# Layer-1 softplus, router exponential and combine-weight split rescheduled around the shared-expert loop

A Trainium2 kernel in raw Bass, reviewed for correctness before it was run.

## The reference

~~~python
import numpy as np
import jax
import jax.numpy as jnp
def _softmax(x, axis=-1):
    return jax.nn.softmax(x, axis=axis)
def _gelu(x):
    return jax.nn.gelu(x, approximate=True)
def _silu(x):
    return jax.nn.silu(x)
def _sigmoid(x):
    return jax.nn.sigmoid(x)
def _layernorm(x, axis=-1, eps=1e-05):
    m = jnp.mean(x, axis=axis, keepdims=True)
    v = jnp.var(x, axis=axis, keepdims=True)
    return (x - m) / jnp.sqrt(v + eps)
def _scatter_add(tgt, idx, src, axis=0):
    return tgt.at[idx].add(src)
def _segment_sum(src, seg, n):
    return jax.ops.segment_sum(src, seg, n)
kernel_name = 'mk_prb_d2_jaxref_r8_6e8930'
def setup_inputs(seed: int=0):
    np.random.seed(seed)
    _w = jnp.asarray
    def _L0_attn_setup():
        import jax, jax.numpy as jnp
        import numpy as np
        from jax import lax
        B, S, D = (4, 512, 128)
        EPS = 1e-06
        def gate_loop_operator(k, v, q, a):
            def binary_operator(e_i, e_j):
                a_i, kv_i = e_i
                a_j, kv_j = e_j
                return (a_j * a_i, a_j * kv_i + kv_j)
            kv = (k * v).astype(jnp.complex64)
            _, y = lax.associative_scan(binary_operator, (a, kv), axis=1)
            return q * jnp.real(y)
        key = jax.random.key(seed)
        ks = jax.random.split(key, 8)
        std = 0.01
        return {'x': jax.random.normal(ks[0], (B, S, D), dtype=jnp.float32), 'wq': jax.random.normal(ks[1], (D, D), dtype=jnp.float32) * std, 'wk': jax.random.normal(ks[2], (D, D), dtype=jnp.float32) * std, 'wv': jax.random.normal(ks[3], (D, D), dtype=jnp.float32) * std, 'wa': jax.random.normal(ks[4], (D, 2 * D), dtype=jnp.float32) * std, 'wg': jax.random.normal(ks[5], (D, D), dtype=jnp.float32) * std, 'wo': jax.random.normal(ks[6], (D, D), dtype=jnp.float32) * std, 'rms_scale': jnp.ones((D,), dtype=jnp.float32)}
    _L0_attn_in = _L0_attn_setup()
    def _L0_ffn_setup():
        import jax, jax.numpy as jnp
        import numpy as np
        TOP_K = 2
        key = jax.random.key(seed)
        k1, k2, k3, k4 = jax.random.split(key, 4)
        B, S, H, F, E = (2, 256, 128, 352, 8)
        hidden_states = jax.random.normal(k1, (B, S, H), dtype=jnp.float32)
        wqkv = jax.random.normal(k2, (3 * E, H), dtype=jnp.float32) * 0.02
        w1 = jax.random.normal(k3, (E, 2 * F, H), dtype=jnp.float32) * 0.02
        w2 = jax.random.normal(k4, (E, H, F), dtype=jnp.float32) * 0.02
        return {'hidden_states': hidden_states, 'wqkv': wqkv, 'w1': w1, 'w2': w2}
    _L0_ffn_in = _L0_ffn_setup()
    def _L1_attn_setup():
        import jax, jax.numpy as jnp
        import numpy as np
        B, T, H, N = (4, 256, 128, 16)
        DT_MIN, DT_MAX = (0.001, 0.1)
        A_INIT_MIN, A_INIT_MAX = (0.5, 2.0)
        def _inv_softplus(x):
            return x + jnp.log(-jnp.expm1(-x))
        def _reference_tuple_inner(x, A_log, B_mat, C_mat, D_vec, W_dt, b_dt):
            u = x
            A = -jnp.exp(A_log)
            dt = jax.nn.softplus(jnp.einsum('bth,gh->btg', u, W_dt) + b_dt)
            state0 = jnp.zeros((u.shape[0], A_log.shape[0], A_log.shape[1]), dtype=u.dtype)
            def step(state, inp):
                dt_t, u_t = inp
                dtA = dt_t[..., None]
                A_bar = jnp.exp(dtA * A)
                state = A_bar * state + dtA * B_mat * u_t[..., None]
                y_t = jnp.einsum('bhn,hn->bh', state, C_mat) + D_vec * u_t
                return (state, y_t)
            state_final, ys = jax.lax.scan(step, state0, (dt.transpose(1, 0, 2), u.transpose(1, 0, 2)))
            out = ys.transpose(1, 0, 2)
            return (out, state_final)
        key = jax.random.key(seed)
        kx, ka, kb, kc, kw, kdt = jax.random.split(key, 6)
        x = jax.random.normal(kx, (B, T, H), dtype=jnp.float32)
        A_log = jax.random.uniform(ka, (H, N), minval=np.log(A_INIT_MIN), maxval=np.log(A_INIT_MAX), dtype=jnp.float32)
        B_mat = 0.02 * jax.random.normal(kb, (H, N), dtype=jnp.float32)
        C_mat = 0.02 * jax.random.normal(kc, (H, N), dtype=jnp.float32)
        D_vec = jnp.ones((H,), dtype=jnp.float32)
        W_dt = 0.02 * jax.random.normal(kw, (H, H), dtype=jnp.float32)
        b_dt = _inv_softplus(jax.random.uniform(kdt, (H,), minval=DT_MIN, maxval=DT_MAX, dtype=jnp.float32))
        return {'x': x, 'A_log': A_log, 'B_mat': B_mat, 'C_mat': C_mat, 'D_vec': D_vec, 'W_dt': W_dt, 'b_dt': b_dt}
    _L1_attn_in = _L1_attn_setup()
    def _L1_ffn_setup():
        import jax, jax.numpy as jnp
        import numpy as np
        B, S, D = (4, 64, 128)
        E, K, H = (64, 8, 32)
        ES, HS = (2, 256)
        key = jax.random.key(seed)
        ks = jax.random.split(key, 8)
        scale = 0.02
        rn = lambda k, shape, s: jax.random.normal(k, shape, jnp.float32) * s
        return {'x': rn(ks[0], (B, S, D), 1.0), 'router_w': rn(ks[1], (D, E), scale), 'router_b': jnp.zeros((E,), jnp.float32), 'w1': rn(ks[2], (E, D, H), scale), 'b1': jnp.zeros((E, H), jnp.float32), 'w2': rn(ks[3], (E, H, D), scale), 'b2': jnp.zeros((E, D), jnp.float32), 'sw1': rn(ks[4], (ES, D, HS), scale), 'sb1': jnp.zeros((ES, HS), jnp.float32), 'sw2': rn(ks[5], (ES, HS, D), scale), 'sb2': jnp.zeros((ES, D), jnp.float32)}
    _L1_ffn_in = _L1_ffn_setup()
    _d = {'L0_attn_x': _L0_attn_in['x'], 'L0_attn_wq': _L0_attn_in['wq'], 'L0_attn_wk': _L0_attn_in['wk'], 'L0_attn_wv': _L0_attn_in['wv'], 'L0_attn_wa': _L0_attn_in['wa'], 'L0_attn_wg': _L0_attn_in['wg'], 'L0_attn_wo': _L0_attn_in['wo'], 'L0_attn_rms_scale': _L0_attn_in['rms_scale'], 'L0_ffn_wqkv': _L0_ffn_in['wqkv'], 'L0_ffn_w1': _L0_ffn_in['w1'], 'L0_ffn_w2': _L0_ffn_in['w2'], 'L1_attn_A_log': _L1_attn_in['A_log'], 'L1_attn_B_mat': _L1_attn_in['B_mat'], 'L1_attn_C_mat': _L1_attn_in['C_mat'], 'L1_attn_D_vec': _L1_attn_in['D_vec'], 'L1_attn_W_dt': _L1_attn_in['W_dt'], 'L1_attn_b_dt': _L1_attn_in['b_dt'], 'L1_ffn_router_w': _L1_ffn_in['router_w'], 'L1_ffn_router_b': _L1_ffn_in['router_b'], 'L1_ffn_w1': _L1_ffn_in['w1'], 'L1_ffn_b1': _L1_ffn_in['b1'], 'L1_ffn_w2': _L1_ffn_in['w2'], 'L1_ffn_b2': _L1_ffn_in['b2'], 'L1_ffn_sw1': _L1_ffn_in['sw1'], 'L1_ffn_sb1': _L1_ffn_in['sb1'], 'L1_ffn_sw2': _L1_ffn_in['sw2'], 'L1_ffn_sb2': _L1_ffn_in['sb2']}
    _x0 = _d['L0_attn_x']
    _d['L0_attn_x'] = jax.random.normal(jax.random.fold_in(jax.random.key(seed), 1), (4, 512, 128), dtype=_x0.dtype)
    del _x0
    return _d
def reference(L0_attn_x, L0_attn_wq, L0_attn_wk, L0_attn_wv, L0_attn_wa, L0_attn_wg, L0_attn_wo, L0_attn_rms_scale, L0_ffn_wqkv, L0_ffn_w1, L0_ffn_w2, L1_attn_A_log, L1_attn_B_mat, L1_attn_C_mat, L1_attn_D_vec, L1_attn_W_dt, L1_attn_b_dt, L1_ffn_router_w, L1_ffn_router_b, L1_ffn_w1, L1_ffn_b1, L1_ffn_w2, L1_ffn_b2, L1_ffn_sw1, L1_ffn_sb1, L1_ffn_sw2, L1_ffn_sb2):
    def _L0_attn_ref(x, wq, wk, wv, wa, wg, wo, rms_scale):
        import jax, jax.numpy as jnp
        import numpy as np
        from jax import lax
        B, S, D = (4, 512, 128)
        EPS = 1e-06
        def gate_loop_operator(k, v, q, a):
            def binary_operator(e_i, e_j):
                a_i, kv_i = e_i
                a_j, kv_j = e_j
                return (a_j * a_i, a_j * kv_i + kv_j)
            kv = (k * v).astype(jnp.complex64)
            _, y = lax.associative_scan(binary_operator, (a, kv), axis=1)
            return q * jnp.real(y)
        xn = x * lax.rsqrt(jnp.mean(x * x, axis=-1, keepdims=True) + EPS) * rms_scale
        q = xn @ wq
        k = xn @ wk
        v = xn @ wv
        a = xn @ wa
        g = xn @ wg
        a_r, a_i = jnp.split(a, 2, axis=-1)
        a_c = lax.complex(a_r, a_i)
        magnitude = jax.nn.sigmoid(jnp.abs(a_c))
        phase = jnp.angle(a_c)
        a_c = magnitude * jnp.exp(1j * phase)
        y = gate_loop_operator(k, v, q, a_c)
        y = y * jax.nn.silu(g)
        return y @ wo
    def _L0_ffn_ref(hidden_states, wqkv, w1, w2):
        import jax, jax.numpy as jnp
        import numpy as np
        TOP_K = 2
        b, s, h = hidden_states.shape
        E = w1.shape[0]
        mixed = hidden_states @ wqkv.T
        q, k, v = jnp.split(mixed, 3, axis=-1)
        q = q.astype(jnp.float32)
        k = k.astype(jnp.float32)
        v = v.astype(jnp.float32)
        attn = jax.nn.softmax(q[..., :, None] * k[..., None, :], axis=-1)
        logits = jnp.einsum('bsej,bsj->bse', attn, v).reshape(-1, E)
        top_logits, idx = jax.lax.top_k(logits, TOP_K)
        scores = jax.nn.softmax(top_logits.astype(jnp.float32), axis=-1).astype(hidden_states.dtype)
        N = b * s
        x = hidden_states.reshape(N, h)
        token_ids = jnp.repeat(jnp.arange(N), TOP_K)
        expert_ids = idx.reshape(-1)
        x_rep = x[token_ids]
        out = jnp.zeros_like(x_rep)
        for e in range(E):
            h1 = x_rep @ w1[e].T
            a, g = jnp.split(h1, 2, axis=-1)
            he = jax.nn.silu(a) * g @ w2[e].T
            out = out + jnp.where((expert_ids == e)[:, None], he, jnp.zeros((), out.dtype))
        out = out * scores.reshape(-1, 1)
        combined = out.reshape(N, TOP_K, h).sum(axis=1)
        return combined.reshape(b, s, h)
    def _L1_attn_ref(x, A_log, B_mat, C_mat, D_vec, W_dt, b_dt):
        import jax, jax.numpy as jnp
        import numpy as np
        B, T, H, N = (4, 256, 128, 16)
        DT_MIN, DT_MAX = (0.001, 0.1)
        A_INIT_MIN, A_INIT_MAX = (0.5, 2.0)
        def _inv_softplus(x):
            return x + jnp.log(-jnp.expm1(-x))
        def _reference_tuple_inner(x, A_log, B_mat, C_mat, D_vec, W_dt, b_dt):
            u = x
            A = -jnp.exp(A_log)
            dt = jax.nn.softplus(jnp.einsum('bth,gh->btg', u, W_dt) + b_dt)
            state0 = jnp.zeros((u.shape[0], A_log.shape[0], A_log.shape[1]), dtype=u.dtype)
            def step(state, inp):
                dt_t, u_t = inp
                dtA = dt_t[..., None]
                A_bar = jnp.exp(dtA * A)
                state = A_bar * state + dtA * B_mat * u_t[..., None]
                y_t = jnp.einsum('bhn,hn->bh', state, C_mat) + D_vec * u_t
                return (state, y_t)
            state_final, ys = jax.lax.scan(step, state0, (dt.transpose(1, 0, 2), u.transpose(1, 0, 2)))
            out = ys.transpose(1, 0, 2)
            return (out, state_final)
        return _reference_tuple_inner(x, A_log, B_mat, C_mat, D_vec, W_dt, b_dt)[0]
    def _L1_ffn_ref(x, router_w, router_b, w1, b1, w2, b2, sw1, sb1, sw2, sb2):
        import jax, jax.numpy as jnp
        import numpy as np
        B, S, D = (4, 64, 128)
        E, K, H = (64, 8, 32)
        ES, HS = (2, 256)
        b_, s_, d_ = x.shape
        xf = x.reshape(-1, d_)
        probs = jax.nn.softmax(xf @ router_w + router_b, axis=-1)
        tw, ti = jax.lax.top_k(probs, K)
        tw = tw / jnp.sum(tw, axis=-1, keepdims=True)
        def body(acc, p):
            W1, B1, W2, B2, e = p
            h = jax.nn.silu(xf @ W1 + B1) @ W2 + B2
            cw = jnp.sum(jnp.where(ti == e, tw, 0.0), axis=-1)
            return (acc + cw[:, None] * h, None)
        routed, _ = jax.lax.scan(body, jnp.zeros_like(xf), (w1, b1, w2, b2, jnp.arange(w1.shape[0])))
        def shared_mlp(W1, B1, W2, B2):
            return jax.nn.silu(xf @ W1 + B1) @ W2 + B2
        shared = jnp.sum(jax.vmap(shared_mlp)(sw1, sb1, sw2, sb2), axis=0)
        return (routed + shared).reshape(b_, s_, d_)
    x = L0_attn_x
    xn = _layernorm(x, axis=-1)
    x = x + _L0_attn_ref(xn, L0_attn_wq, L0_attn_wk, L0_attn_wv, L0_attn_wa, L0_attn_wg, L0_attn_wo, L0_attn_rms_scale) + _L0_ffn_ref(xn, L0_ffn_wqkv, L0_ffn_w1, L0_ffn_w2)
    xn = _layernorm(x, axis=-1)
    x = x + _L1_attn_ref(xn, L1_attn_A_log, L1_attn_B_mat, L1_attn_C_mat, L1_attn_D_vec, L1_attn_W_dt, L1_attn_b_dt) + _L1_ffn_ref(xn, L1_ffn_router_w, L1_ffn_router_b, L1_ffn_w1, L1_ffn_b1, L1_ffn_w2, L1_ffn_b2, L1_ffn_sw1, L1_ffn_sb1, L1_ffn_sw2, L1_ffn_sb2)
    return x
_drawn_inputs = setup_inputs
def setup_inputs(seed=0):
    import zlib
    import numpy as np
    out = dict(_drawn_inputs(seed))
    spreads = {'L0_attn_rms_scale': (1.0, 0.6),
     'L1_attn_D_vec': (1.0, 0.2),
     'L1_ffn_router_b': (0.0, 0.586),
     'L1_ffn_b1': (0.0, 0.8),
     'L1_ffn_b2': (0.0, 0.442),
     'L1_ffn_sb1': (0.0, 1.916),
     'L1_ffn_sb2': (0.0, 0.334)}
    factors = {'L0_attn_wq': 8.0,
     'L0_attn_wk': 8.0,
     'L0_attn_wv': 8.0,
     'L0_attn_wa': 8.0,
     'L0_attn_wg': 8.0,
     'L0_attn_wo': 8.0,
     'L0_ffn_wqkv': 8.0,
     'L0_ffn_w1': 8.0,
     'L0_ffn_w2': 8.0,
     'L1_attn_A_log': 8.0,
     'L1_attn_B_mat': 64.0,
     'L1_attn_C_mat': 64.0,
     'L1_attn_W_dt': 64.0,
     'L1_attn_b_dt': 64.0,
     'L1_ffn_router_w': 3.553,
     'L1_ffn_w1': 8.0,
     'L1_ffn_w2': 8.0,
     'L1_ffn_sw1': 5.927}
    for name, (base, spread) in spreads.items():
        noise = np.random.default_rng([zlib.crc32(name.encode()), seed]).standard_normal(out[name].shape)
        drawn = base * np.exp(spread * noise) if base else spread * noise
        out[name] = jnp.asarray(drawn.astype(out[name].dtype))
    for name, factor in factors.items():
        out[name] = (out[name] * factor).astype(out[name].dtype)
    return out
~~~

## The kernel before

This version passed the check below.

Parts that the change does not touch are left out, as marked.

~~~python
import math
from contextlib import ExitStack
import concourse.bass as bass
from concourse import mybir
ALU = mybir.AluOpType
ACT = mybir.ActivationFunctionType
AX = mybir.AxisListType.X
F32 = mybir.dt.float32
F32R = mybir.dt.float32r
BF16 = mybir.dt.bfloat16
P = 128
TB = 512
ROUND_TURN = 1.5 * 2.0 ** 10
ROUND_INT = 1.5 * 2.0 ** 23
V_RMS, V_D, V_BDT, V_SB2, V_SB1, V_B1 = 0, 1, 2, 3, 5, 9
N_VEC = 25
class Chain:
    def __init__(self, eng, sem, at=0):
        self.eng, self.sem, self.base, self.n = eng, sem, at, 0
    def __call__(self, ins):
        ins.then_inc(self.sem, 1)
        self.n += 1
# ... lines 23 to 25 left out
def program(nc, x, wq, wk, wv, wa, wg, wo, rms_scale, wqkv, w1, w2, A_log, B_mat, C_mat, D_vec, W_dt, b_dt,
            router_w, router_b, rw1, rb1, rw2, rb2, sw1, sb1, sw2, sb2, out):
    NB, T, D = x.shape
    NTOK = NB * T
    NT = NTOK // P
    TPB = TB // P
    E0, F2, _ = w1.shape
    F = F2 // 2
    FT = [(s, min(P, F - s)) for s in range(0, F, P)]
    NF = len(FT)
    E1, _, H1 = rw1.shape
    GE = P // H1
    NG = E1 // GE
    NS = A_log.shape[1]
    ES, _, HS = sw1.shape
    NSH = ES * HS // P
    LN_EPS, RMS_EPS = 1e-5, 1e-6
    TOPK = 2
# ... lines 44 to 48 left out
    with ExitStack() as ctx:
        def sb(name, shape, dt=F32):
            return ctx.enter_context(nc.sbuf_tensor(name, shape, dt))
        def sem(name):
            return ctx.enter_context(nc.semaphore(name))
# ... lines 54 to 91 left out
        qkv = sb("qkv", [P, NT, 3 * E0])
        pair = sb("pair", [P, NT, E0 * E0])
        pair2 = sb("pair2", [P, NT, E0 * E0])
        rsm = sb("rsm", [P, 4, NT, E0])
# ... lines 96 to 109 left out
        y_t = xn_tok[:].rearrange("p a b -> p (a b)")
        dt_t = sb("dt_t", [P, NTOK])
        win_t = sb("win_t", [P, NTOK])
        cw_b2 = sb("cw_b2", [E1, 2, TB])
# ... lines 114 to 119 left out
        psum = ctx.enter_context(nc.psum_tensor("psum", [P, 8, TB], F32))
        ps = [psum[:, n, :] for n in range(8)]
        x_in = [sem(f"x_in{b}") for b in range(NB)]
        turn_in, proj_in, late_in = sem("turn_in"), sem("proj_in"), sem("late_in")
        e_in = [sem(f"e_in{j}") for j in range(2)]
        g_in = [sem(f"g_in{j}") for j in range(2)]
        g_w2_in = [sem(f"g_w2_in{j}") for j in range(2)]
        dve_own, act_own, pool_own = sem("dve_own"), sem("act_own"), sem("pool_own")
        out_done = sem("out_done")
        consts_ready = sem("consts_ready")
        var_ready, root_ready, rms_ready = sem("var_ready"), sem("root_ready"), sem("rms_ready")
        tok_ready = sem("tok_ready")
        small_turned, small_hi, small_copied = sem("small_turned"), sem("small_hi"), sem("small_copied")
        weights_split = sem("weights_split")
        turned, hi_ready, lo_ready = sem("turned"), sem("hi_ready"), sem("lo_ready")
        qkv_t_made, qkv_t_copied = sem("qkv_t_made"), sem("qkv_t_copied")
        qkv_made, qkv_copied = sem("qkv_made"), sem("qkv_copied")
        r0_arg, r0_exp = sem("r0_arg"), sem("r0_exp")
        e_turned, e_copied, e_split, w2_ready = sem("e_turned"), sem("e_copied"), sem("e_split"), sem("w2_ready")
        a_made, g_made, silu_done, gated = sem("a_made"), sem("g_made"), sem("silu_done"), sem("gated")
        o_made, o_added = sem("o_made"), sem("o_added")
        att_pe, att_act, att_dve, att_pool = sem("att_pe"), sem("att_act"), sem("att_dve"), sem("att_pool")
        dt_made, dt_left, sp_exp, sp_log = sem("dt_made"), sem("dt_left"), sem("sp_exp"), sem("sp_log")
        sp_poly, win_ready = sem("sp_poly"), sem("win_ready")
        lg_made, lg_biased = sem("lg_made"), sem("lg_biased")
        logits_made, r1_arg, r1_exp = sem("logits_made"), sem("r1_arg"), sem("r1_exp")
        cw_ready, cw_turned, cw_copied, cw_split = sem("cw_ready"), sem("cw_turned"), sem("cw_copied"), sem("cw_split")
        sh_made, sh_silu, sh_used, b2_used = sem("sh_made"), sem("sh_silu"), sem("sh_used"), sem("b2_used")
        g_split, h_made, cwx_made = sem("g_split"), sem("h_made"), sem("cwx_made")
        tanh_done, c1_done, hid_done, g_out = sem("tanh_done"), sem("c1_done"), sem("hid_done"), sem("g_out")
        decay_ready, scanned, weighted, y_added = sem("decay_ready"), sem("scanned"), sem("weighted"), sem("y_added")
        y_done, sum_ready, sum_turned, x2_ready = (
            sem("y_done"), sem("sum_ready"), sem("sum_turned"), sem("x2_ready"))
        def product(pe, acc, w_hi, w_lo, m_hi, m_lo):
            pe.matmul(acc, w_hi, m_hi, start=True, stop=False)
            pe.matmul(acc, w_lo, m_hi, start=False, stop=False)
            return pe.matmul(acc, w_hi, m_lo, start=False, stop=True)
        def blk(buf, b):
            return buf[:, b * TB:(b + 1) * TB]
        act_passed, pool_passed = sem("act_passed"), sem("pool_passed")
        NBLK = NB
        EPI = 2
        STEPS = EPI * NBLK * NF
        OUTS = EPI * NBLK
        N_ATT_PE, N_ATT_ACT, N_ATT_DVE, N_ATT_POOL = 7, 16, 25, 4
        CW_STEPS = (3, 4, 7, 8)
        GPI = 2
        GSTEPS = GPI * NBLK
        hid_ring = [hid[:, r, 0, :] for r in range(2)]
        c1_ring = [hid[:, r, 1, :] for r in range(2)]
        RING = 4
        decay_ring = [at[n] for n in ("k", "kv", "m2", "mag")]
        state_ring = [at[n] for n in ("ar", "ai", "decay", "theta")]
        term_ring = [at[n] for n in ("sq", "neg", "q", "s0")]
        softplus_bufs = [[at[n] for n in names] for names in (
            ("s0", "s1", "q"), ("m2", "decay", "mag"), ("k", "kv", "ar"), ("ai", "neg", "sq"))]
        A = {n: a[:, :] for n, a in at.items()}
        qkv_t = hid[:, :, :, :].rearrange("p a b t -> p (a b t)")[0:3 * E0, :]
        block = ctx.enter_context(nc.Block())
        @block.sync
        def _(sp):
            def load_expert(e, j):
                for half in range(2):
                    r0 = half * F
                    sp.dma_start(e_raw1[j][:, half * NF:half * NF + 2, :],
                                 w1[e, r0:r0 + 2 * P, :].rearrange("... (c p) d -> ... p c d", p=P)
                                 ).then_inc(e_in[j], 16)
                    sp.dma_start(e_raw1[j][0:FT[2][1], half * NF + 2, :],
                                 w1[e, r0 + 2 * P:r0 + F, :]).then_inc(e_in[j], 16)
                sp.dma_start(e_raw2[j][:, :], w2[e, :, :]).then_inc(e_in[j], 16)
            def load_group(g, j):
                load_group_w1(g, j)
                load_group_w2(g, j)
            def load_group_w1(g, j):
                sp.dma_start(g_raw1[j][:, :, :], rw1[bass.ds(g * GE, GE), :, :].rearrange("e d h -> d e h")
                             ).then_inc(g_in[j], 16)
            def load_group_w2(g, j):
                sp.dma_start(g_w2[j][:, :], rw2[bass.ds(g * GE, GE), :, :].rearrange("e h d -> (e h) d")
                             ).then_inc(g_w2_in[j], 16)
            for b in range(NB):
                sp.dma_start(res[:, b * TPB:(b + 1) * TPB, :], x_v[:, b * TPB:(b + 1) * TPB, :]).then_inc(x_in[b], 16)
            sp.dma_start(turn_raw[0:3 * E0, 0, :], wqkv).then_inc(turn_in, 16)
            sp.dma_start(turn_raw[:, 1, :], W_dt).then_inc(turn_in, 16)
            sp.dma_start(vec_raw[V_RMS:V_RMS + 1, :], row(rms_scale)).then_inc(turn_in, 16)
            sp.dma_start(vec_raw[V_D:V_D + 1, :], row(D_vec)).then_inc(turn_in, 16)
            sp.dma_start(vec_raw[V_BDT:V_BDT + 1, :], row(b_dt)).then_inc(turn_in, 16)
            sp.dma_start(vec_raw[V_SB2:V_SB2 + ES, :], sb2).then_inc(turn_in, 16)
            sp.dma_start(vec_raw[V_SB1:V_SB1 + NSH, :], sb1.rearrange("e (c h) -> (e c) h", h=P)
# ... lines 208 to 210 left out
            load_expert(0, 0)
            for n, w in enumerate((wk, wv, None, None, wg, wq)):
                if w is not None:
                    sp.dma_start(proj_raw[:, n, :], w).then_inc(proj_in, 16)
            sp.dma_start(proj_raw[:, 2:4, :], wa.rearrange("d (c h) -> d c h", h=P)).then_inc(proj_in, 16)
# ... lines 216 to 243 left out
        def _(pool):
# ... lines 245 to 279 left out
            pool.nop().then_inc(weights_split, 1)
            def split_group(j):
                split(g_raw1[j][:, :, :].rearrange("p e h -> p (e h)"), g_hi[j][:, :], g_lo[j][:, :])
                own(pool.tensor_copy(sel_now[j][:, :], sel[:, j * P:(j + 1) * P]))
                pool.nop().then_inc(g_split, 1)
            for j in range(GPI):
                pool.wait_ge(g_in[j], 16)
                split_group(j)
            n0 = own.n
            def turn(i, last):
                nonlocal own
                own = Chain(pool, pool_own, i * 3 * EPI + n0)
                def attend(out, a, b, op):
                    pool.nop().then_inc(pool_passed, 1)
                    pool.tensor_tensor(out, a, b, op).then_inc(att_pool, 1)
                def dve_step(n):
                    pool.wait_ge(att_dve, i * N_ATT_DVE + 1 + n)
                def next_expert(j):
                    pool.wait_ge(e_copied, i * 2 * EPI + 2 * EPI + 2 * j + 1)
                    pool.wait_ge(g_made, i * STEPS + (j + 1) * NBLK * NF)
                    pool.nop().then_inc(pool_passed, 1)
                    expert_w1(j)
                    pool.wait_ge(e_copied, i * 2 * EPI + 2 * EPI + 2 * j + 2)
                    pool.wait_ge(o_made, i * OUTS + (j + 1) * NBLK + 2)
                    pool.nop().then_inc(pool_passed, 1)
                    expert_w2(j)
                pool.wait_ge(att_act, i * N_ATT_ACT + 1 + 9)
                attend(A["q"], A["q"], A["sq"], ALU.mult)
                dve_step(12)
                attend(A["ai"], A["theta"], A["ar"], ALU.subtract)
                if not last:
                    next_expert(0)
                dve_step(18)
                attend(A["mag"], A["kv"], A["neg"], ALU.mult)
                dve_step(20)
                attend(A["ai"], A["ai"], A["neg"], ALU.mult)
                if not last:
                    next_expert(1)
            with pool.Fori(0, NB - 1) as i:
                turn(i, False)
            turn(NB - 1, True)
            own = Chain(pool, pool_own, n0 + (NB - 1) * 3 * EPI)
            for b in range(NBLK):
                pool.wait_ge(sp_exp, b + 1)
                e, _, p = softplus_bufs[b]
                own(pool.tensor_scalar(p[:, :], e[:, :], -1.0 / 4, 1.0 / 3, ALU.mult, ALU.add))
                own(pool.tensor_tensor(p[:, :], p[:, :], e[:, :], ALU.mult))
                own(pool.tensor_scalar(p[:, :], p[:, :], 1.0, -1.0 / 2, ALU.mult, ALU.add))
                own(pool.tensor_tensor(p[:, :], p[:, :], e[:, :], ALU.mult))
                own(pool.tensor_scalar(p[:, :], p[:, :], 1.0, 1.0, ALU.mult, ALU.add))
                own(pool.tensor_tensor(p[:, :], p[:, :], e[:, :], ALU.mult))
                pool.nop().then_inc(sp_poly, 1)
            pool.wait_ge(cw_turned, NBLK)
            own(pool.tensor_scalar(y_t, u_t, vec_t[:, V_D:V_D + 1], 0.0, ALU.mult, ALU.add))
            n0 = own.base + own.n
            def group_turn(i, last):
                own = Chain(pool, pool_own, i * (GSTEPS + 3 * GPI) + n0)
                for s in range(GSTEPS):
                    j, tb = divmod(s, NBLK)
                    pool.wait_ge(weighted, i * GSTEPS + s + 1 + RING)
                    pool.nop().then_inc(pool_passed, 1)
                    own(pool.tensor_tensor(blk(y_t, tb), blk(y_t, tb), term_ring[s % RING][:, :], ALU.add))
                    pool.nop().then_inc(y_added, 1)
                    if s % NBLK == NBLK - 1 and not last:
                        pool.wait_ge(g_in[j], i * 16 + 32)
                        pool.wait_ge(cwx_made, i * GSTEPS + (j + 1) * NBLK)
                        own_split(own, i, j)
            def own_split(own, i, j):
                src = g_raw1[j][:, :, :].rearrange("p e h -> p (e h)")
                pool.nop().then_inc(pool_passed, 1)
                own(pool.tensor_scalar(g_hi[j][:, :], src, 1.0, 0.0, ALU.mult, ALU.add))
                own(pool.tensor_tensor(g_lo[j][:, :], src, g_hi[j][:, :].bitcast(F32), ALU.subtract))
                own(pool.tensor_copy(sel_now[j][:, :], sel[:, bass.ds((i * GPI + GPI + j) * P, P)]))
                pool.nop().then_inc(g_split, 1)
            pool.nop().then_inc(y_added, RING)
            with pool.Fori(0, NG // GPI - 1) as i:
                group_turn(i, False)
            group_turn(NG // GPI - 1, True)
            pool.nop().then_inc(y_done, 1)
        @block.scalar
        def _(act):
            act.wait_ge(var_ready, 1)
            act.activation(nrm[:, 1, :], nrm[:, 0, :], ACT.Sqrt).then_inc(root_ready, 1)
            own = Chain(act, act_own)
            act.wait_ge(small_turned, 1)
# ... lines 365 to 370 left out
            for b in range(NBLK):
                act.wait_ge(turned, b + 1)
                act.activation(blk(xn_hi, b), ps[b][:, :], ACT.Copy).then_inc(hi_ready, 1)
            def copy_w1(j, before):
                act.wait_ge(e_turned, before + 1)
# ... lines 376 to 384 left out
            for b in range(NBLK):
                act.wait_ge(qkv_t_made, b + 1)
                act.activation(blk(qkv_t, b), ps[b][0:3 * E0, :], ACT.Copy).then_inc(qkv_t_copied, 1)
            act.nop().then_inc(silu_done, 2)
            act.nop().then_inc(att_act, 1)
            copy_w1(0, 0)
            copy_w2(0, 0, 4)
            act.wait_ge(r0_arg, 1)
            act.activation(pair[:, :, :], pair[:, :, :], ACT.Exp).then_inc(r0_exp, 1)
            act.wait_ge(rms_ready, 1)
            act.wait_ge(tok_ready, NT)
            for t in range(NT):
                act.activation(xr_tok[:, t, :], xn_tok[:, t, :], ACT.Copy, scale=nrm[:, 5, t:t + 1]
                               ).then_inc(tok_ready, 1)
            copy_w1(1, 2)
            copy_w2(1, 2, 5)
            for b in range(NBLK):
                act.wait_ge(turned, NBLK + b + 1)
                act.activation(blk(xr_hi, b), ps[4 + b][:, :], ACT.Identity,
                               scale=vec_t[:, V_RMS:V_RMS + 1]).then_inc(hi_ready, 1)
            act.wait_ge(r0_arg, 2)
            act.activation(rsm[:, 1, :, :], rsm[:, 1, :, :], ACT.Exp).then_inc(r0_exp, 1)
            act.wait_ge(late_in, 16 * 8)
            own(act.activation(ssm_a[:, :], ssm_raw[:, 0, :], ACT.Exp))
            own(act.activation(ssm_a[:, :], ssm_a[:, :], ACT.Copy, scale=-1.0))
            own(act.activation(b1_half[:, :], vec_t[:, V_B1:V_B1 + NG], ACT.Copy, scale=0.5))
            n0 = own.n
            def turn(i, last):
# ... lines 413 to 419 left out
                def attention(s):
# ... lines 421 to 427 left out
                    if s == 6:
                        pe_step(4)
                        att(act.activation(A["ai"], ps[7][:, :], ACT.Copy))
                        att(act.activation(A["m2"], A["ai"], ACT.Square))
                        att(act.activation(A["neg"], A["ar"], ACT.Abs))
                    if s == 8:
                        pe_step(5)
# ... lines 435 to 444 left out
                    if s == 17:
                        dve_step(17)
                        att(act.activation(A["m2"], A["theta"], ACT.Abs))
                        att(act.activation(A["mag"], A["theta"], ACT.Sin, scale=math.pi))
                        att(act.activation(A["k"], A["m2"], ACT.Sin, scale=-math.pi, bias=half_pi[:, 0:1]))
                        att(act.activation(A["theta"], A["mag"], ACT.Square))
                        att(act.activation(A["m2"], A["theta"], ACT.Copy, scale=-2.0, bias=1.0))
                for s in range(STEPS):
                    M = FT[s % NF][1]
                    act.wait_ge(a_made, i * STEPS + s + 1)
                    act.wait_ge(gated, i * STEPS + s + 1)
                    act.activation(sil[0:M, s % 2, :], ps[s % 2][0:M, :], ACT.Silu).then_inc(silu_done, 1)
                    attention(s)
                    if last:
                        continue
                    copied = (i + 1) * 2 * EPI
                    if s == 12:
                        act.wait_ge(e_split, i * EPI + 1)
                        copy_w1(0, copied)
                    if s == 15:
                        act.wait_ge(w2_ready, i * EPI + 1)
                        copy_w2(0, copied, 6)
                    if s == 18:
                        act.wait_ge(e_split, i * EPI + 2)
                        copy_w1(1, copied + 2)
                    if s == 21:
                        act.wait_ge(w2_ready, i * EPI + 2)
                        copy_w2(1, copied + 2, 7)
                assert att.n == N_ATT_ACT
            with act.Fori(0, NB - 1) as i:
                turn(i, False)
            turn(NB - 1, True)
            own = Chain(act, act_own, n0 + (NB - 1) * 3 * EPI)
            act.activation(warm[:, 0:1], half_pi[:, :], ACT.Sqrt)
            act.wait_ge(var_ready, 3)
            act.activation(nrm[:, 1, :], nrm[:, 0, :], ACT.Sqrt).then_inc(root_ready, 1)
            act.activation(warm[:, 1:2], half_pi[:, :], ACT.Exp)
            for b in range(NBLK):
                act.wait_ge(turned, 2 * NBLK + b + 1)
                own(act.activation(blk(u_t, b), ps[b][:, :], ACT.Copy))
                act.activation(blk(xn_hi, b), blk(u_t, b), ACT.Copy).then_inc(hi_ready, 1)
            for b in range(NBLK):
                act.wait_ge(dt_made, b + 1)
                own(act.activation(blk(dt_t, b), ps[4 + b][:, :], ACT.Identity, bias=vec_t[:, V_BDT:V_BDT + 1]))
                act.nop().then_inc(dt_left, 1)
            for b in range(NBLK):
                e = softplus_bufs[b][0]
                own(act.activation(e[:, :], blk(dt_t, b), ACT.Abs))
                own(act.activation(e[:, :], e[:, :], ACT.Exp, scale=-1.0))
                act.nop().then_inc(sp_exp, 1)
            act.wait_ge(r1_arg, 1)
            act.activation(pair[:, :, :], pair[:, :, :], ACT.Exp).then_inc(r1_exp, 1)
            for b in range(NBLK):
                e, l, _ = softplus_bufs[b]
                act.activation(l[:, :], e[:, :], ACT.Ln, bias=1.0).then_inc(sp_log, 1)
            def copy_cw(b):
                act.wait_ge(cw_turned, b + 1)
                if b >= 2:
                    act.wait_ge(b2_used, b - 1)
                act.activation(cw_b2[:, b % 2, :], ps[b % 2][0:E1, :], ACT.Copy, scale=2.0).then_inc(cw_copied, 1)
            for c in range(NSH * NBLK):
                k, tb = divmod(c, NBLK)
                for b, at_step in enumerate(CW_STEPS):
                    if c == at_step:
                        copy_cw(b)
                act.wait_ge(sh_made, c + 1)
                if c >= 2:
                    act.wait_ge(sh_used, c - 1)
                act.activation(hid[:, c % 2, 2, :], ps[2 + c % 2][:, :], ACT.Silu,
                               bias=vec_t[:, V_SB1 + k:V_SB1 + k + 1]).then_inc(sh_silu, 1)
            act.activation(warm[:, 2:3], half_pi[:, :], ACT.Exp)
            act.nop().then_inc(tanh_done, 2)
            act.nop().then_inc(weighted, RING)
            def decay(i, s):
                act.wait_ge(scanned, i * GSTEPS + s + 1)
                act.nop().then_inc(act_passed, 1)
                act.activation(decay_ring[s % RING][:, :], blk(dt_t, s % NBLK), ACT.Exp,
                               scale=ssm_a[:, bass.ds(i * GPI + s // NBLK, 1)]).then_inc(decay_ready, 1)
            def group_turn(i, last):
                for s in range(GSTEPS):
                    g = i * GPI + s // NBLK
                    act.wait_ge(h_made, i * GSTEPS + s + 1)
                    act.wait_ge(c1_done, i * GSTEPS + s + 1)
                    act.nop().then_inc(act_passed, 1)
                    act.activation(sil[:, s % 2, :], ps[s % 2][:, :], ACT.Tanh, scale=0.5,
                                   bias=b1_half[:, bass.ds(g, 1)]).then_inc(tanh_done, 1)
                    if s + 2 < GSTEPS:
                        decay(i, s + 2)
                    elif not last:
                        decay(i + 1, s + 2 - GSTEPS)
                    act.wait_ge(scanned, i * GSTEPS + s + 1 + RING)
                    act.wait_ge(y_added, i * GSTEPS + s + 1)
                    act.nop().then_inc(act_passed, 1)
                    act.activation(term_ring[s % RING][:, :], state_ring[s % RING][:, :], ACT.Copy,
                                   scale=ssm_cb[:, bass.ds(g, 1)]).then_inc(weighted, 1)
            act.wait_ge(win_ready, NBLK)
            for s in range(2):
                decay(0, s)
            with act.Fori(0, NG // GPI - 1) as i:
                group_turn(i, False)
            group_turn(NG // GPI - 1, True)
        @block.vector
        def _(dve):
            own = Chain(dve, dve_own)
            def norm_stats(layer, done=0):
# ... lines 550 to 558 left out
                own.wait()
                own(dve.tensor_scalar(nrm[:, 0, :], mv[:, :, 1], LN_EPS, None, ALU.add))
                dve.nop().then_inc(var_ready, 1)
            norm_stats(0)
# ... lines 563 to 565 left out
            own(dve.tensor_tensor(nrm[:, 3, :], nrm[:, 3, :], nrm[:, 2, :], ALU.mult))
            own(dve.tensor_scalar(nrm[:, 3, :], nrm[:, 3, :], RMS_EPS, None, ALU.add))
            dve.nop().then_inc(var_ready, 1)
            for t in range(NT):
# ... lines 570 to 579 left out
            for b in range(NBLK):
                dve.wait_ge(hi_ready, b + 1)
                dve.tensor_tensor(blk(xn_lo, b), ps[b][:, :], blk(xn_hi, b).bitcast(F32), ALU.subtract
                                  ).then_inc(lo_ready, 1)
            dve.wait_ge(qkv_made, 1)
# ... lines 585 to 588 left out
            def over_e(a):
                return a[:, :, :, None].to_broadcast([P, NT, E0, E0])
            def over_j(a):
                return a[:, :, None, :].to_broadcast([P, NT, E0, E0])
            pr = pair[:, :, :].rearrange("p t (e j) -> p t e j", j=E0)
            pr2 = pair2[:, :, :].rearrange("p t (e j) -> p t e j", j=E0)
            q, k, v = (qkv[:, :, n * E0:(n + 1) * E0] for n in range(3))
# ... lines 596 to 622 left out
            for b in range(NBLK):
                dve.wait_ge(hi_ready, NBLK + b + 1)
                dve.scalar_tensor_tensor(blk(xr_lo, b), ps[4 + b][:, :], vec_t[:, V_RMS:V_RMS + 1],
                                         blk(xr_hi, b).bitcast(F32), ALU.mult, ALU.subtract).then_inc(lo_ready, 1)
            dve.wait_ge(r0_exp, 2)
            own(dve.tensor_tensor(ex, ex, chosen, ALU.mult))
            own(dve.tensor_reduce(rrow[:, 1, :], ex, AX, ALU.add))
            own(dve.reciprocal(rrow[:, 2, :], rrow[:, 1, :]))
            own(dve.tensor_tensor(score0[:, :, :], ex, rrow[:, 2, :, None].to_broadcast([P, NT, E0]), ALU.mult))
            dve.nop().then_inc(o_added, 2)
            def gate(i, s):
                tb, ft = divmod(s % (NBLK * NF), NF)
                M = FT[ft][1]
# ... lines 636 to 740 left out
            dve.wait_ge(root_ready, 3)
            own(dve.reciprocal(nrm[:, 2, :], nrm[:, 1, :]))
            for t in range(NT):
                dve.tensor_scalar(xn_tok[:, t, :], res[:, t, :], mv[:, t, 0:1], nrm[:, 2, t:t + 1],
                                  ALU.subtract, ALU.mult).then_inc(tok_ready, 1)
            for b in range(NBLK):
                dve.wait_ge(hi_ready, 2 * NBLK + b + 1)
                dve.tensor_tensor(blk(xn_lo, b), blk(u_t, b), blk(xn_hi, b).bitcast(F32), ALU.subtract
                                  ).then_inc(lo_ready, 1)
            dve.wait_ge(late_in, 16 * 8)
            top = rsm[:, 0, :, :]
            for b in range(NBLK):
                dve.wait_ge(lg_made, b + 1)
                if b >= 2:
                    dve.wait_ge(logits_made, b - 1)
                dve.tensor_scalar(cw_b2[:, b % 2, :], ps[b][0:E1, :], rbias[:, 0:1], None, ALU.add
                                  ).then_inc(lg_biased, 1)
            logits = psum[:, 0:2, :].rearrange("p b (t e) -> p (b t) e", e=E1)
            dve.wait_ge(logits_made, NBLK)
            for t in range(NT):
                dve.max(top[:, t, :], logits[:, t, :]).then_inc(dve_own, 1)
            own.n += NT
            own.wait()
            for t in range(NT):
                dve.match_replace(pair2[:, t, :], top[:, t, :], logits[:, t, :], -3.0e38).then_inc(dve_own, 1)
            own.n += NT
            own.wait()
            own(dve.tensor_tensor(pair2[:, :, :], logits, pair2[:, :, :], ALU.not_equal))
            own(dve.tensor_tensor(pair[:, :, :], logits, top[:, :, 0:1].to_broadcast([P, NT, E1]), ALU.subtract))
            dve.nop().then_inc(r1_arg, 1)
            dve.wait_ge(r1_exp, 1)
            own(dve.tensor_tensor(pair[:, :, :], pair[:, :, :], pair2[:, :, :], ALU.mult))
            own(dve.tensor_reduce(rrow[:, 0, :], pair[:, :, :], AX, ALU.add))
            own(dve.reciprocal(rrow[:, 1, :], rrow[:, 0, :]))
            own(dve.tensor_scalar(rrow[:, 1, :], rrow[:, 1, :], 0.5, None, ALU.mult))
            dve.wait_ge(turned, 3 * NBLK)
            for n in range(2):
                own(dve.tensor_tensor(xn_tok[:, :, n * E1:(n + 1) * E1], pair[:, :, :],
                                      rrow[:, 1, :, None].to_broadcast([P, NT, E1]), ALU.mult))
            dve.nop().then_inc(cw_ready, 1)
            def split_cw(b):
                dve.wait_ge(cw_turned, b + 1)
                dve.wait_ge(cw_copied, b + 1)
                own(dve.tensor_copy(blk(cw_hl, b), ps[b % 2][:, :]))
                low = cw_hl[E1:P, b * TB:(b + 1) * TB]
                own(dve.tensor_tensor(low, ps[b % 2][E1:P, :], low.bitcast(F32), ALU.subtract))
                dve.nop().then_inc(cw_split, 1)
            def softplus(b):
                e, l, p = softplus_bufs[b]
                mask = at["theta"]
                dve.wait_ge(sp_log, b + 1)
                dve.wait_ge(sp_poly, b + 1)
                own(dve.tensor_scalar(mask[:, :], e[:, :], 2.0 ** -6, None, ALU.is_lt))
                own(dve.copy_predicated(l[:, :], mask[:, :].bitcast(mybir.dt.uint32), p[:, :]))
                own(dve.scalar_tensor_tensor(blk(dt_t, b), blk(dt_t, b), 0.0, l[:, :], ALU.max, ALU.add))
                own(dve.tensor_tensor(blk(win_t, b), blk(dt_t, b), blk(u_t, b), ALU.mult))
                dve.nop().then_inc(win_ready, 1)
            for half in (0, 2):
                split_cw(half)
                split_cw(half + 1)
                softplus(half)
                softplus(half + 1)
            dve.nop().then_inc(c1_done, 2)
            dve.nop().then_inc(hid_done, 2)
            dve.nop().then_inc(scanned, RING)
            def scan(i, s):
                dve.wait_ge(decay_ready, i * GSTEPS + s + 1)
                dve.wait_ge(weighted, i * GSTEPS + s + 1)
                dve.tensor_tensor_scan(state_ring[s % RING][:, :], decay_ring[s % RING][:, :],
                                       blk(win_t, s % NBLK), 0.0, ALU.mult, ALU.add).then_inc(scanned, 1)
            def group_turn(i, last):
                for s in range(GSTEPS):
                    g = i * GPI + s // NBLK
                    c = i * GSTEPS + s
                    dve.wait_ge(tanh_done, c + 3)
                    dve.wait_ge(cwx_made, c + 1)
                    dve.wait_ge(hid_done, c + 1)
                    dve.scalar_tensor_tensor(c1_ring[s % 2], sil[:, s % 2, :], 1.0, ps[2 + s % 2][:, :],
                                             ALU.add, ALU.mult).then_inc(c1_done, 1)
                    if s + 1 < GSTEPS:
                        scan(i, s + 1)
                    elif not last:
                        scan(i + 1, 0)
                    dve.wait_ge(c1_done, c + 3)
                    dve.wait_ge(g_out, c + 1)
                    dve.scalar_tensor_tensor(hid_ring[s % 2], ps[s % 2][:, :], vec_t[:, bass.ds(g + V_B1, 1)],
                                             c1_ring[s % 2], ALU.add, ALU.mult).then_inc(hid_done, 1)
            scan(0, 0)
            with dve.Fori(0, NG // GPI - 1) as i:
                group_turn(i, False)
            group_turn(NG // GPI - 1, True)
            dve.wait_ge(g_out, NG * NBLK + 2)
            dve.wait_ge(y_done, 1)
            for b in range(NBLK):
                own(dve.scalar_tensor_tensor(blk(y_t, b), ps[4 + b][:, :], sb2_sum[:, 0:1], blk(y_t, b),
                                             ALU.add, ALU.add))
                dve.nop().then_inc(sum_ready, 1)
            for b in range(NBLK):
                dve.wait_ge(sum_turned, b + 1)
                r = res[:, b * TPB:(b + 1) * TPB, :].rearrange("p t d -> p (t d)")
                dve.tensor_tensor(r, r, ps[b][:, :], ALU.add).then_inc(x2_ready, 1)
        @block.tensor
        def _(pe):
# ... lines 844 to 855 left out
            def turn_w1(j, loads):
                pe.wait_ge(e_in[j], loads)
                for half in range(2):
                    for n, (f0, m) in enumerate(FT):
                        ins = pe.transpose(ps[6 + half][:, f0:f0 + m], e_raw1[j][0:m, half * NF + n, :],
                                           ident[0:m, 0:m])
                ins.then_inc(e_turned, 1)
# ... lines 863 to 868 left out
            for b in range(NBLK):
                pe.wait_ge(hi_ready, b + 1)
                pe.wait_ge(lo_ready, b + 1)
                product(pe, ps[b][0:3 * E0, :], turn_hi[:, 0, 0:3 * E0], turn_lo[:, 0, 0:3 * E0],
                        blk(xn_hi, b), blk(xn_lo, b)).then_inc(qkv_t_made, 1)
            for t in range(NT):
                pe.wait_ge(qkv_t_copied, t // TPB + 1)
# ... lines 876 to 885 left out
            def hidden(i, s):
# ... lines 887 to 892 left out
                product(pe, ps[s % 2][0:m, :], e_hi[j][:, f0:f0 + m], e_lo[j][:, f0:f0 + m],
                        blk(xn_hi, tb), blk(xn_lo, tb)).then_inc(a_made, 1)
                pe.wait_ge(gated, i * STEPS + s + 1)
                product(pe, ps[2 + s % 2][0:m, :], e_hi[j][:, F + f0:F + f0 + m], e_lo[j][:, F + f0:F + f0 + m],
                        blk(xn_hi, tb), blk(xn_lo, tb)).then_inc(g_made, 1)
            def output(i, o, tiles):
                j, tb = divmod(o, NBLK)
# ... lines 900 to 960 left out
            AHEAD = 2
# ... lines 962 to 985 left out
            for b in range(NBLK):
                pe.wait_ge(hi_ready, 2 * NBLK + b + 1)
                pe.wait_ge(lo_ready, 2 * NBLK + b + 1)
                product(pe, ps[b][0:E1, :], rout_hi[:, :], rout_lo[:, :], blk(xn_hi, b), blk(xn_lo, b)
                        ).then_inc(lg_made, 1)
                product(pe, ps[4 + b][:, :], turn_hi[:, 1, :], turn_lo[:, 1, :], blk(xn_hi, b), blk(xn_lo, b)
                        ).then_inc(dt_made, 1)
            for b in range(NBLK):
# ... lines 994 to 999 left out
            def shared_in(c):
# ... lines 1001 to 1004 left out
                product(pe, ps[2 + c % 2][:, :], sw1_hi[:, e, n * P:(n + 1) * P], sw1_lo[:, e, n * P:(n + 1) * P],
                        blk(xn_hi, tb), blk(xn_lo, tb)).then_inc(sh_made, 1)
            def shared_out(c):
                k, tb = divmod(c, NBLK)
# ... lines 1009 to 1013 left out
            def turn_cw(b):
                pe.wait_ge(cw_ready, 1)
                if b >= 2:
                    pe.wait_ge(cw_copied, b - 1)
                    pe.wait_ge(cw_split, b - 1)
                for n in range(TPB):
                    ins = pe.transpose(ps[b % 2][:, n * P:(n + 1) * P], xn_tok[:, b * TPB + n, :], ident[:, :])
                ins.then_inc(cw_turned, 1)
            def second_biases(b):
                pe.wait_ge(cw_copied, b + 1)
                pe.matmul(ps[4 + b][:, :], b2_sb[:, :], cw_b2[:, b % 2, :], start=False, stop=False,
                          skip_group_check=True).then_inc(b2_used, 1)
            shared_in(0)
            for c in range(NSH * NBLK):
                for b, at_step in enumerate(CW_STEPS):
                    if c == at_step:
                        turn_cw(b)
                if c + 1 < NSH * NBLK:
                    shared_in(c + 1)
                shared_out(c)
                for b, at_step in enumerate(CW_STEPS):
                    if c == max(at_step, NBLK) + 1 + b % 2:
                        second_biases(b)
            pe.wait_ge(cw_split, NBLK)
            def expert_in(i, s):
                j, tb = divmod(s, NBLK)
                if tb == 0:
                    pe.wait_ge(g_split, i * GPI + j + 1)
                pe.wait_ge(hid_done, i * GSTEPS + s + 1)
                product(pe, ps[s % 2][:, :], g_hi[j][:, :], g_lo[j][:, :], blk(xn_hi, tb), blk(xn_lo, tb)
                        ).then_inc(h_made, 1)
                pe.wait_ge(c1_done, i * GSTEPS + s + 1)
                pe.matmul(ps[2 + s % 2][:, :], sel_now[j][:, :], blk(cw_hl, tb), start=True, stop=True
                          ).then_inc(cwx_made, 1)
            def expert_out(i, s, last):
# ... lines 1049 to 1073 left out
_INS = ['L0_attn_x', 'L0_attn_wq', 'L0_attn_wk', 'L0_attn_wv', 'L0_attn_wa', 'L0_attn_wg', 'L0_attn_wo',
# ... lines 1075 to 1078 left out
def kernel(**inputs):
# ... lines 1080 to 1085 left out
    for name in _INS:
        a = _np.ascontiguousarray(inputs[name])
        arrays[f"in_{name}"] = a
        args.append(nc.dram_tensor(f"in_{name}", a.shape, _mybir.dt.from_np(a.dtype), kind="ExternalInput").ap())
    x = arrays["in_L0_attn_x"]
    args.append(nc.dram_tensor("out_0", x.shape, _mybir.dt.from_np(x.dtype), kind="ExternalOutput").ap())
# ... lines 1092 to 1095 left out
~~~

## The change

The change moves the router's exponential and the softplus Abs/Exp/Ln work on ScalarE from before the shared-expert loop to its step `NBLK`, so the first Silu steps start sooner. The log1p polynomial is shared out: GpSimd keeps the first `POOL_LOGS` blocks and VectorE computes the rest with fused `scalar_tensor_tensor` steps. The combine-weight evacuation order is reversed, so VectorE splits each transposed block first and ScalarE's `copy_cw` follows on `cw_split`. `CW_STEPS` moves the first transpose to step 4 to match.

~~~diff
--- before.py
+++ after.py
@@ -161,9 +161,10 @@
         EPI = 2
         STEPS = EPI * NBLK * NF
         OUTS = EPI * NBLK
         N_ATT_PE, N_ATT_ACT, N_ATT_DVE, N_ATT_POOL = 7, 16, 25, 4
-        CW_STEPS = (3, 4, 7, 8)
+        CW_STEPS = (4, 4, 7, 8)
+        POOL_LOGS = 2
         GPI = 2
         GSTEPS = GPI * NBLK
         hid_ring = [hid[:, r, 0, :] for r in range(2)]
         c1_ring = [hid[:, r, 1, :] for r in range(2)]
@@ -318,9 +319,9 @@
             with pool.Fori(0, NB - 1) as i:
                 turn(i, False)
             turn(NB - 1, True)
             own = Chain(pool, pool_own, n0 + (NB - 1) * 3 * EPI)
-            for b in range(NBLK):
+            for b in range(POOL_LOGS):
                 pool.wait_ge(sp_exp, b + 1)
                 e, _, p = softplus_bufs[b]
                 own(pool.tensor_scalar(p[:, :], e[:, :], -1.0 / 4, 1.0 / 3, ALU.mult, ALU.add))
                 own(pool.tensor_tensor(p[:, :], p[:, :], e[:, :], ALU.mult))
@@ -486,25 +487,26 @@
             for b in range(NBLK):
                 act.wait_ge(dt_made, b + 1)
                 own(act.activation(blk(dt_t, b), ps[4 + b][:, :], ACT.Identity, bias=vec_t[:, V_BDT:V_BDT + 1]))
                 act.nop().then_inc(dt_left, 1)
-            for b in range(NBLK):
-                e = softplus_bufs[b][0]
-                own(act.activation(e[:, :], blk(dt_t, b), ACT.Abs))
-                own(act.activation(e[:, :], e[:, :], ACT.Exp, scale=-1.0))
-                act.nop().then_inc(sp_exp, 1)
-            act.wait_ge(r1_arg, 1)
-            act.activation(pair[:, :, :], pair[:, :, :], ACT.Exp).then_inc(r1_exp, 1)
-            for b in range(NBLK):
-                e, l, _ = softplus_bufs[b]
-                act.activation(l[:, :], e[:, :], ACT.Ln, bias=1.0).then_inc(sp_log, 1)
             def copy_cw(b):
-                act.wait_ge(cw_turned, b + 1)
+                act.wait_ge(cw_split, b + 1)
                 if b >= 2:
                     act.wait_ge(b2_used, b - 1)
                 act.activation(cw_b2[:, b % 2, :], ps[b % 2][0:E1, :], ACT.Copy, scale=2.0).then_inc(cw_copied, 1)
             for c in range(NSH * NBLK):
                 k, tb = divmod(c, NBLK)
+                if c == NBLK:
+                    act.wait_ge(r1_arg, 1)
+                    act.activation(pair[:, :, :], pair[:, :, :], ACT.Exp).then_inc(r1_exp, 1)
+                    for b in range(NBLK):
+                        e = softplus_bufs[b][0]
+                        own(act.activation(e[:, :], blk(dt_t, b), ACT.Abs))
+                        own(act.activation(e[:, :], e[:, :], ACT.Exp, scale=-1.0))
+                        act.nop().then_inc(sp_exp, 1)
+                    for b in range(NBLK):
+                        e, l, _ = softplus_bufs[b]
+                        act.activation(l[:, :], e[:, :], ACT.Ln, bias=1.0).then_inc(sp_log, 1)
                 for b, at_step in enumerate(CW_STEPS):
                     if c == at_step:
                         copy_cw(b)
                 act.wait_ge(sh_made, c + 1)
@@ -779,26 +781,35 @@
                                       rrow[:, 1, :, None].to_broadcast([P, NT, E1]), ALU.mult))
             dve.nop().then_inc(cw_ready, 1)
             def split_cw(b):
                 dve.wait_ge(cw_turned, b + 1)
-                dve.wait_ge(cw_copied, b + 1)
                 own(dve.tensor_copy(blk(cw_hl, b), ps[b % 2][:, :]))
                 low = cw_hl[E1:P, b * TB:(b + 1) * TB]
                 own(dve.tensor_tensor(low, ps[b % 2][E1:P, :], low.bitcast(F32), ALU.subtract))
                 dve.nop().then_inc(cw_split, 1)
             def softplus(b):
                 e, l, p = softplus_bufs[b]
                 mask = at["theta"]
                 dve.wait_ge(sp_log, b + 1)
-                dve.wait_ge(sp_poly, b + 1)
+                if b < POOL_LOGS:
+                    dve.wait_ge(sp_poly, b + 1)
                 own(dve.tensor_scalar(mask[:, :], e[:, :], 2.0 ** -6, None, ALU.is_lt))
                 own(dve.copy_predicated(l[:, :], mask[:, :].bitcast(mybir.dt.uint32), p[:, :]))
                 own(dve.scalar_tensor_tensor(blk(dt_t, b), blk(dt_t, b), 0.0, l[:, :], ALU.max, ALU.add))
                 own(dve.tensor_tensor(blk(win_t, b), blk(dt_t, b), blk(u_t, b), ALU.mult))
                 dve.nop().then_inc(win_ready, 1)
+            split_cw(0)
+            split_cw(1)
+            for b in range(POOL_LOGS, NBLK):
+                e, _, p = softplus_bufs[b]
+                dve.wait_ge(sp_exp, b + 1)
+                own(dve.tensor_scalar(p[:, :], e[:, :], -1.0 / 4, None, ALU.mult))
+                for c in (1.0 / 3, -1.0 / 2, 1.0):
+                    own(dve.scalar_tensor_tensor(p[:, :], p[:, :], c, e[:, :], ALU.add, ALU.mult))
             for half in (0, 2):
-                split_cw(half)
-                split_cw(half + 1)
+                if half:
+                    split_cw(2)
+                    split_cw(3)
                 softplus(half)
                 softplus(half + 1)
             dve.nop().then_inc(c1_done, 2)
             dve.nop().then_inc(hid_done, 2)
~~~

## The check

The check is the build for the chip, then a run in the instruction-level simulator with its race detector on. The run must end, and the outputs must be finite and agree with the reference within bounds. The ways it can end:

A. it passes
B. a data race: two accesses to the same memory (SBUF, PSUM or DRAM) that nothing orders, a PSUM bank conflict among them
C. a semaphore race: a wait that different increments can meet, or an increment or clear that is not ordered with a wait and can change what the wait sees
D. deadlock or hang: instructions wait on each other for ever, whether the build finds the cycle, the simulator stops, or the run times out
E. NaN or inf turns up in an output or on the way
F. wrong values: finite, but they differ from the reference by more than the check allows
G. a read of memory that was never written or still holds another tile's data, or an access out of bounds
H. the build refuses the kernel: no space, an operand or instruction that the hardware rules do not allow, or a check of the builder such as low-precision accumulation
I. the chip stops the program with an error

## The review, before the run

Sizes: NBLK = 4, NSH = 4, so the shared loop has 16 steps. E1 = 64 and POOL_LOGS = 2. Dependent `own(...)` calls follow each other with no other wait, so `Chain` is taken to wait after each increment. The `nop` increments placed after them then mark completion.

**Reversed order on ps[0]/ps[1] (riskiest).**
- VectorE reads the bank after `cw_turned >= b+1`. ScalarE now reads it after `act.wait_ge(cw_split, b + 1)`. The two reads of one bank never overlap, and the PE write reaches ScalarE through VectorE.
- Refill is safe: `turn_cw(2)` and `turn_cw(3)` still wait for both `cw_copied >= b-1` and `cw_split >= b-1`.
- `cw_split` used to imply `cw_copied`, and no longer does. The wait `pe.wait_ge(cw_split, NBLK)` before `expert_in` therefore does not by itself protect ScalarE's last reads of ps[0] and ps[1].
- `second_biases(b)` closes this gap. It waits `cw_copied >= b+1` and runs at c = 5, 6, 8 and 10, all before `expert_in` in PE program order.

**Deadlock, traced.**
- PE reaches c = 4 having issued `shared_in(4)` and `shared_out(3)`. `shared_out(3)` needs only Silu 0..3.
- ScalarE finishes those Silus before its c = 4 block, so holding `r1_exp` until then blocks nobody.
- `r1_arg` depends on the logits, which PE makes before the shared loop.
- Then `r1_exp` leads to `cw_ready`, `turn_cw(0)`, `turn_cw(1)`, and `cw_split` 1 and 2. ScalarE emits all four `sp_exp` and four `sp_log` before it waits on `cw_split`, so VectorE's polynomial and `softplus(0)`, `softplus(1)` can proceed.
- At c = 7, `copy_cw(2)` needs `cw_split` 3 and `b2_used` 1. `turn_cw(2)` has its counts from c = 4, and `second_biases(0)` at c = 5 needs only Silu 5.
- At c = 8, `copy_cw(3)` needs `cw_split` 4 and `b2_used` 2. The latter comes at c = 6 after Silu 6. There is no cycle.

**Counts.**
- GpSimd raises `sp_poly` twice, and VectorE waits on it only under `if b < POOL_LOGS`.
- `sp_exp`, `sp_log`, `win_ready`, `cw_split` and `cw_copied` each reach 4, and each is raised by one engine.
- GpSimd's `own` is 12 shorter, but `n0 = own.base + own.n` is recomputed. VectorE's `own` is 8 longer, and its later Fori does not use it.

**Softplus buffers.**
- GpSimd writes `q` and `mag`; VectorE writes `ar` and `sq`. They are disjoint.
- VectorE reads `k` and `ai` after `sp_exp` 3 and 4, and both ScalarE writes of `e` go through `own`.
- Ring reuse in the group phase starts after `act.wait_ge(win_ready, NBLK)`, or on VectorE itself after `own` waits.
- VectorE is the new writer of `ar` and `sq`, which GpSimd read in layer-0 attention. The attention results must pass through `att_pool` before layer 1, though the consumer is in elided lines. This place deserves the least trust.

**Other buffers.**
- `cw_b2`: rewriting slots 0 and 1 follows `logits_made` through VectorE; later rewrites wait on `b2_used`.
- ps[2] and ps[3]: the logits in them have been read by `lg_biased` 4, which the last logits transpose needs before `shared_in(0)`.
- ps[4..7]: the `dt_t` copies still precede the first Silu on ScalarE.
- `y_t` over `xn_tok`: GpSimd still waits `cw_turned >= NBLK`. `u_t` is complete before `sp_exp` 1.

**Numerics.** VectorE computes -e/4, then (p+1/3)e, (p-1/2)e and (p+1)e. This equals e - e²/2 + e³/3 - e⁴/4, GpSimd's polynomial. `copy_predicated` still uses it only for e < 2^-6.

**Legality and initialisation.** The operand forms already occur elsewhere in this kernel. The new polynomial's SBUF inputs start at partition 0, and no read precedes its write. The Trainium skill's PSUM page forbids two engines in the same bank and quadrant at once, and the waits above respect that.

Chances: A 0.92, B 0.03, C 0.01, D 0.02, E 0.003, F 0.007, G 0.003, H 0.005, I 0.002.
Forecast: A

## The result

The version passed the check.

## An earlier try

An earlier version of this change deadlocked:

~~~text
DeadlockException: Deadlock detected!
simulate(): machine quiescent with 21 timeline(s) still parked — deadlock:
  core 0 I-1224: parked on SemWait { wait: SyncWait { sync_type: semaphore, id: 176, ant_name: Some("scanned"), wait_mode: sem_ge_imm, wait_value: Some(1), wait_reg: None }, receive_overhead_ns: 4 }
  core 0 I-197: parked on SemWait { wait: SyncWait { sync_type: semaphore, id: 174, ant_name: Some("g_out"), wait_mode: sem_ge_reg, wait_value: None, wait_reg: Some("SP_tmp_194") }, receive_overhead_ns: 0 }
  core 0 I-2639: parked on SemWait { wait: SyncWait { sync_type: semaphore, id: 175, ant_name: Some("decay_ready"), wait_mode: sem_ge_imm, wait_value: Some(1), wait_reg: None }, receive_overhead_ns: 11 }
  core 0 I-4114: parked on DeviceAcquire { device: Engine { engine: PE, component: WAIT_STAGE }, role: OTHER, parts: DeviceParts { mask: 65535, mode: 0 } }
  core 0 I-4114: parked on SemWait { wait: SyncWait { sync_type: semaphore, id: 173, ant_name: Some("hid_done"), wait_mode: sem_ge_imm, wait_value: Some(1), wait_reg: None }, receive_overhead_ns: 29 }
[cut]
~~~

From that version to this one:

~~~diff
--- before.py
+++ after.py
@@ -805,18 +805,21 @@
                 own(dve.tensor_scalar(p[:, :], e[:, :], -1.0 / 4, None, ALU.mult))
                 for c in (1.0 / 3, -1.0 / 2, 1.0):
                     own(dve.scalar_tensor_tensor(p[:, :], p[:, :], c, e[:, :], ALU.add, ALU.mult))
             for half in (0, 2):
                 if half:
                     split_cw(2)
                     split_cw(3)
                 softplus(half)
                 softplus(half + 1)
+            dve.nop().then_inc(c1_done, 2)
+            dve.nop().then_inc(hid_done, 2)
+            dve.nop().then_inc(scanned, RING)
             def scan(i, s):
                 dve.wait_ge(decay_ready, i * GSTEPS + s + 1)
                 dve.wait_ge(weighted, i * GSTEPS + s + 1)
                 dve.tensor_tensor_scan(state_ring[s % RING][:, :], decay_ring[s % RING][:, :],
                                        blk(win_t, s % NBLK), 0.0, ALU.mult, ALU.add).then_inc(scanned, 1)
             def group_turn(i, last):
                 for s in range(GSTEPS):
                     g = i * GPI + s // NBLK
                     c = i * GSTEPS + s
~~~

## Which parts matter

Each of these was run through the same check:

- the change without its part at lines 490 to 501 (from `for b in range(NBLK):`) of the kernel before: failed with a data race ("RaceCondition: Single-core race (core 0) / READ(pair) without proper synchronization with prior op WRITE(pair) which is DVE instruction #530, but this READ is only synchronized with DVE instructions through #529. / Prior Instruction I-2566 : DVE TensorTensor wait:S[r1_exp]>=1 out=[dt.float32@pair_set:[[1024, 128], [1, 1024]]] in=[dt.float32@pair_set:[[1024, 128], [1, 1024]], dt.float32@pair2_set:[[1024, 128], [1, 1024]]] op=AluOpType.mult  update:S[dve_own]++1")
- the change without its part at lines 507 to 507 (from `for b, at_step in enumerate(CW_STEPS):`) of the kernel before: deadlocked ("DeadlockException: Deadlock detected! / simulate(): machine quiescent with 52 timeline(s) still parked — deadlock: /   core 0 I-1148: parked on SemWait { wait: SyncWait { sync_type: semaphore, id: 163, ant_name: Some("cw_split"), wait_mode: sem_ge_imm, wait_value: Some(1), wait_reg: None }, receive_overhead_ns: 8 }")
- the change without its part at lines 792 to 800 (from `dve.wait_ge(sp_poly, b + 1)`) of the kernel before: deadlocked ("DeadlockException: Deadlock detected! / simulate(): machine quiescent with 25 timeline(s) still parked — deadlock: /   core 0 I-1224: parked on SemWait { wait: SyncWait { sync_type: semaphore, id: 154, ant_name: Some("win_ready"), wait_mode: sem_ge_imm, wait_value: Some(4), wait_reg: None }, receive_overhead_ns: 4 }")

## Why

The version passed. Three runs with a part left out and one earlier try show some of the pieces that carry it.

**Router exponential, issued once.** Inside step `c == NBLK`, `act.wait_ge(r1_arg, 1)` orders the in-place `pair` exponential after VectorE's subtract. `r1_exp` then orders VectorE's multiply after it.

- With lines 490 to 501 of the kernel before left as they were, the old and the new Exp both stood in ScalarE's stream. `r1_arg` was already 1, so nothing ordered the second Exp after the multiply. The run reported `READ(pair) without proper synchronization`, naming the VectorE multiply that waits on `r1_exp` as the earlier write. The second Exp as the reader is inferred, because the reader is not printed.
- That part also holds the change in `copy_cw` from `cw_turned` to `cw_split`. The run stopped on `pair`, so it does not settle that wait.

**Place of the exponential on ScalarE.** In VectorE's code order `dve.wait_ge(r1_exp, 1)` comes before the `cw_ready` increment and before `split_cw(0)`. `copy_cw(0)` on ScalarE waits `cw_split >= 1`. The Exp must therefore stand ahead of `copy_cw(0)` on ScalarE.

- With the inserted block left out, nothing raises `r1_exp`. VectorE stops there, and the printed waiter is on `cw_split` for 1.
- `CW_STEPS = (4, 4, 7, 8)` keeps that order. A first entry of 3 would put `copy_cw(0)` at `c = 3`, ahead of the Exp at `c = 4`, which by the code closes a cycle (not run).

**Polynomial shared between two engines.** GpSimd raises `sp_poly` `POOL_LOGS` = 2 times. VectorE waits on it only under `if b < POOL_LOGS` and computes blocks 2 and 3 itself after `sp_exp` reaches 3 and 4.

- With lines 792 to 800 as before, `softplus(2)` waits for `sp_poly >= 3`. GpSimd has only two increments, so `win_ready` stops at 2. The run shows a waiter on `win_ready` for 4. The VectorE wait itself is not among the printed lines.
- Both forms give e - e²/2 + e³/3 - e⁴/4.

**Reversed reads of ps[0] and ps[1].** VectorE reads after `cw_turned`; ScalarE reads after `act.wait_ge(cw_split, b + 1)`.

- `turn_cw(2)` and `turn_cw(3)` wait for both `cw_copied` and `cw_split` at `b - 1`. `second_biases` waits for `cw_copied` at steps 5, 6, 8 and 10, before `expert_in` writes the banks.
- Dropping `dve.wait_ge(cw_copied, b + 1)` from `split_cw` is forced. Kept, it would wait for ScalarE while ScalarE waits for `cw_split` (not run).

**First increments of the group phase.** The earlier try lacked the three `nop` increments of `c1_done`, `hid_done` and `scanned` after the softplus loop.

- On ScalarE, `decay(0, 0)` waits `scanned >= 1`. On VectorE, `scan(0, 0)` is the first remaining raiser of `scanned`, and it waits `decay_ready >= 1`, which `decay(0, 0)` would raise. Each holds the other.
- `expert_in(0, 0)` on PE waits `hid_done >= 1`, raised only in VectorE's `group_turn`, after `scan(0, 0)` in code order.
- The printed waits on `scanned`, `decay_ready` and `hid_done`, each for 1, match. This version has the lines, so all three start ahead.

The evidence does not isolate the `CW_STEPS` edit, the two halves of the reversed bank order, or the new writes to `ar` and `sq`. For these the pass and the printed waits are the support.

## On a chip

By the Trainium skill's ScalarE page ("ScalarE: Activation LUTs"), each switch to a different table set costs about 2.7 µs, and Exp and Ln now stand between Silu steps, so a passing check does not show that the new order is faster on a chip. The tables' real error and the orderings named here have no chip run behind them in anything shown.

## The review in hindsight

The forecast was right. The deciding step was the deadlock trace: the chain from `r1_exp` through `cw_ready`, `turn_cw` and `cw_split` back to `copy_cw`, with the remark that ScalarE emits every `sp_exp` and `sp_log` "before it waits on `cw_split`". The run without the inserted block shows that chain broken. The count of two `sp_poly` increments against the guarded wait is borne out by the run that restored the old lines.

There is one real gap. The counts paragraph covers `sp_exp`, `sp_log`, `win_ready`, `cw_split` and `cw_copied`, but not the three `nop` increments of `c1_done`, `hid_done` and `scanned` that stand directly under the edited loop. The earlier try failed exactly there. Counting `scanned` against `decay(0, 0)`, `hid_done` against `expert_in(0, 0)` and `c1_done` against its own first waits would have closed it; the lines are present, so the forecast held.

The place it trusted least, the new writes to `ar` and `sq`, produced no failure in the runs shown.

## What to carry to other kernels

When work moves between engines or later in one engine's stream, count every semaphore that stands beside the moved lines, including the increments that only give a later loop its first credit; losing three such lines deadlocked the earlier try. When an engine raises a semaphore fewer times, reduce or guard each wait that the lower count cannot meet, and check what now orders the data that the wait covered: two `sp_poly` increments against an unguarded third wait stopped the kernel. A moved in-place step must be deleted at its old place, since its start semaphore is still satisfied and a second copy can race, as the run with the old lines kept did. It must also stay ahead, in its own engine's order, of any wait that its result leads to.
